# A change to a kernel

A Trainium2 kernel in raw Bass. Each change is traced through the code before it is run; then its result is given, and at the end why.

## The inputs

From the reference program:

~~~python
kernel_name = 'mk_xattn_ffn_d1_seqx_r4_9fed02'
~~~

The reference program's inputs, by name, type and shape:

~~~text
x: float32 [2, 1024, 256]
ctx_1024: float32 [2, 77, 256]
L0_xattn_Wq: float32 [256, 512]
L0_xattn_Wk: float32 [256, 512]
L0_xattn_Wv: float32 [256, 512]
L0_xattn_Wo: float32 [512, 256]
L0_xattn_bo: float32 [256]
L0_ffn_Wg: float32 [16, 256]
L0_ffn_We_gate: float32 [16, 128, 256]
L0_ffn_We_up: float32 [16, 128, 256]
L0_ffn_We_down: float32 [16, 256, 128]
L0_ffn_Ws_gate: float32 [512, 256]
L0_ffn_Ws_up: float32 [512, 256]
L0_ffn_Ws_down: float32 [256, 512]
L0_ffn_Wsg: float32 [1, 256]
~~~

## The kernel

This version passes the check below. Parts that the changes do not touch are left out, as marked.

~~~python
from contextlib import ExitStack
import concourse.bass as bass
from concourse import mybir
ALU = mybir.AluOpType
ACT = mybir.ActivationFunctionType
AX = mybir.AxisListType.X
F32 = mybir.dt.float32
F32R = mybir.dt.float32r
BF16 = mybir.dt.bfloat16
I32 = mybir.dt.int32
U32 = mybir.dt.uint32
P = 128
BANK = 512
XS_RING = 10
# ... lines 15 to 22 left out
def build(nc, x, x_t, ctx_t, wk, wv, wq_t, wo, bo, w_router, w_expert, w_shared_in, w_shared_out, out):
    B, N, D = x.shape
    KD = D // P
    INNER = wk.shape[2]
    PAIRS = INNER // P
    M = ctx_t.shape[2] // B
    H = 2 * PAIRS
    HM = H * M
    HALF = HM // 2
    HH = H // 2
    KEYS = [min(P, HM - c) for c in range(0, HM, P)]
    KC = len(KEYS)
    SCALE = float(INNER // H) ** -0.5
    TB = N // P
    T = B * TB
    E = w_expert.shape[0]
    EW = w_expert.shape[2]
    NR = w_router.shape[1]
    SJ = w_shared_out.shape[0] // P
    SHID = SJ * P
    G4 = 4
    GT = G4 * P
    SG = 2
    ST = SG * P
    NG = T // SG
    NG_FIRST = 5
    TG = T // G4
# ... lines 50 to 65 stand in the diff
            return ctx.enter_context(nc.sbuf_tensor(name, shape, dt))
        def psum(name, shape):
# ... lines 68 to 73 left out
        with ExitStack() as early:
# ... lines 75 to 84 left out
            ws_raw = early_sb("ws_raw", [P, KD * 2 * SHID + SJ * D])
            g_low = early_sb("g_low", [P, B, KD, HM], F32R)
            filler = early_sb("filler", [P, D])
        low = sb("low", [P, KD * T * P + SJ * D], F32R)
        hs = sb("hs", [P, 2, 2, SJ, ST], F32R)
# ... lines 90 to 98 stand in the diff
        stats = sb("stats", [P, T, 6])
        moments1 = sb("moments1", [P, T, 2])
# ... lines 101 to 114 left out
        srec = sb("srec", [P, 2, H])
        probs = sb("probs", [P, 2, HM])
# ... lines 117 to 123 stand in the diff
        oh = sb("oh", [P, 2, R8, E])
        slot = sb("slot", [P, R8, E])
        slots = sb("slots", [P, 2, R8, E])
        top1 = sb("top1", [P, R8])
        top2 = sb("top2", [P, R8])
        pick = sb("pick", [P, R8])
        picked = sb("picked", [P, T, E], BF16)
        picked_before = sb("picked_before", [P, E], BF16)
        earlier = sb("earlier", [P, P], BF16)
# ... lines 133 to 139 left out
        counts = sb("counts", [1, E])
# ... lines 141 to 157 left out
        quad = psum("quad", [P, 2, 2, BANK])
        turned = psum("turned", [P, 2, BANK])
# ... lines 160 to 165 stand in the diff
        x2t_low = low[:, 0:KD * T * P].rearrange("p (k c) -> p k c", k=KD)
        wso_low = low[:, KD * T * P:].rearrange("p (j d) -> p j d", j=SJ)
        x2t, wr, wsi, wso = (x2t_high, x2t_low), (wr_high, wr_low), (wsi_high, wsi_low), (wso_high, wso_low)
# ... lines 169 to 172 left out
        for c in range(0, NI + SJ * D, SPLIT):
# ... lines 174 to 177 left out
        ws_slices.insert(0, tuple(w[:, :, :].rearrange("p k n -> p (k n)") for w in (wr_sb, wr_high, wr_low)))
# ... lines 179 to 197 left out
        names = """kv_w_in wv_in wq_in wo_in bo_in wr_in ws_in we_in rows_filled filler_set blocks_cleared
            ident_cleared ident_set kt_in_ps kt_set vt_in_ps vt_set g_in_ps g_high_set g_set vo_in_ps vo_set bo_set
            dve_link pool_link consts_set
# ... lines 201 to 208 stand in the diff
        S = {n: sem(n) for n in names}
        x_in = [sem(f"x_in{c}") for c in range(T // G4)]
        scattered = [[sem(f"scattered{g}_{c}") for c in range(2)] for g in range(TG)]
        xt_in = [sem(f"xt_in{c}") for c in range(TG)]
        xs_in = [sem(f"xs_in{c}") for c in range(XS_RING)]
        ys_sent = [sem(f"ys_sent{c}") for c in range(YS_RING)]
        results_in = [[sem(f"{c}_in{q}") for c in ("first", "second")] for q in range(T // G4)]
        def g_ps(n):
            return quad[:, min(n, 1), :, :] if n < 2 * KD - 1 else result[:, :, :]
        def vt_ps(j):
            return (turned if j < 2 else result)[:, j % 2, 0:B * M]
        def vo_ps(n):
            return (turned[:, 0, 0:D], turned[:, 1, 0:D], result[:, 0, 0:D])[n % 3]
        def shared_bank(n):
            m, last = n - NG_FIRST * SJ, (ET - 1) % 2
            if m < 0:
                return quad[:, n % 4 // 2, n % 2, :]
            return (turned[:, 1 - last, :], turned[:, last, :], quad[:, 0, 1 - last, :], quad[:, 0, last, :],
                    quad[:, 1, last, :], quad[:, 1, 1 - last, :])[m % 6]
        def out_bank(t):
            return turned[:, t % 2, :] if t >= T - SG else result[:, t % 2, :]
# ... lines 230 to 234 left out
        def _(sp):
            sp.dma_start(wk_sb[:, :, :], wk).then_inc(S["kv_w_in"], 16)
            sp.dma_start(wqt_sb[:, :, :], wq_t).then_inc(S["wq_in"], 16)
            sp.dma_start(wv_sb[:, :, :], wv).then_inc(S["wv_in"], 16)
            def load_xt(c):
                sp.dma_start(rows0[:, c * G4:(c + 1) * G4, 0:D], x_t[:, c * G4:(c + 1) * G4, :]).then_inc(xt_in[c], 16)
            load_xt(0)
            sp.dma_start(wo_sb[:, :, :], wo).then_inc(S["wo_in"], 16)
            sp.wait_ge(S["bo_cleared"], 1)
            sp.dma_start(bo_rows[0:M, :], bo.unsqueeze(0).to_broadcast([M, D])).then_inc(S["bo_in"], 16)
            for c in range(1, T // G4):
# ... lines 246 to 252 stand in the diff
            const_rows = xs_dram[CONST0:, :].rearrange("(n p) d -> p n d", p=P)
            sp.dma_start(const_rows[:, :, 0:D], filler[:, :].unsqueeze(1).to_broadcast([P, CONST_BLOCKS, D])).then_inc(S["rows_filled"], 16)
            sp.dma_start(const_rows[:, :, D:XW], spare[:, :, :]).then_inc(S["rows_filled"], 16)
            sp.wait_ge(S["pads_known"], 1)
            for e0 in range(0, E, 4):
                rows_after = [sp.value_load(pad_row[0:1, e:e + 1], min_val=0, max_val=CONST0) for e in range(e0, e0 + 4)]
                for e, row in zip(range(e0, e0 + 4), rows_after):
                    block_row = CONST0 + (E - 1 + e) * P
                    sp.dma_start(xs_dram[bass.ds(row, P), :], xs_dram[block_row:block_row + P, :]).then_inc(S["padded"], 16)
            def row_of(t):
                return sp.value_load(tile_row[0:1, t:t + 1], min_val=0, max_val=CONST0 + (E - 2) * P)
            def load(t, row):
                sp.dma_start(xs[:, t % XS_RING, :], xs_dram[bass.ds(row, P), :]).then_inc(xs_in[t % XS_RING], 16)
            sp.wait_ge(S["experts_set"], 2)
            ahead = [row_of(t) for t in range(4)]
            for g in range(TG):
                for c in range(2):
                    sp.wait_ge(scattered[g][c], 16 * G4)
            sp.wait_ge(S["padded"], 16 * E)
            for t in range(ET):
                if t >= XS_RING:
                    sp.wait_ge(S["xst_in_ps"], t - XS_RING + 1)
                    sp.wait_ge(S["kept"], t - XS_RING + 1)
# ... lines 276 to 278 left out
            for slot in range(YS_RING):
                sp.wait_ge(ys_sent[slot], 16 * len(range(slot, ET, YS_RING)))
            for q in range(T // G4):
                for c, buf in enumerate((first, second)):
                    sp.dma_start(buf[:, q * G4:(q + 1) * G4, :],
# ... lines 284 to 286 left out
            for q in range(TG - 1):
                sp.wait_ge(S["combined"], q + 1)
                b, tb = q * G4 // TB, q * G4 % TB
                sp.dma_start(out_rows[:, b, tb:tb + G4, :], x_all[:, q * G4:(q + 1) * G4, :]).then_inc(S["out_stored"], 16)
            sp.wait_ge(S["combined"], TG)
            last_stores = ((T - 4, 2), (T - 2, 1), (T - 1, 1))
            for t, size in last_stores:
                sp.wait_ge(S["shared_added"], t + size)
                b, tb = t // TB, t % TB
                sp.dma_start(out_rows[:, b, tb:tb + size, :], x_all[:, t:t + size, :]).then_inc(S["out_stored"], 16)
            sp.wait_ge(S["out_stored"], 16 * (TG - 1 + len(last_stores)))
        @block.gpsimd
        def _(pool):
# ... lines 300 to 306 left out
            pool.memset(ident[:, :], 0.0).then_inc(S["ident_cleared"], 1)
            pool.memset(bo_rows[:, :], 0.0).then_inc(S["bo_cleared"], 1)
            pool.memset(filler[:, :], 0.0).then_inc(S["filler_set"], 1)
            linked(pool.memset(spare[:, :, :], 0.0))
            pool.iota(spare[:, :, 0].bitcast(I32), pattern=[[P, CONST_BLOCKS]], base=2 * T * P, channel_multiplier=1).then_inc(S["filler_set"], 1)
# ... lines 312 to 317 stand in the diff
            linked(pool.iota(rows0[:, :, D].bitcast(I32), pattern=[[1, T]], base=0, channel_multiplier=T))
            linked(pool.iota(rank_first[:, :], pattern=[[-1, E]], base=E, channel_multiplier=0,
# ... lines 320 to 339 left out
            def rstd(t):
                pool.wait_ge(S["var2_set"], t + 1)
                pool.tensor_tensor(rstd2[:, t:t + 1], var2[:, t:t + 1], exponent[:, :], ALU.pow).then_inc(S["rstd2_set"], 1)
                pool.wait_ge(S["rstd2_set"], t + 1)
                pool.tensor_tensor(offset2[:, t:t + 1], minus_mean[:, t:t + 1], rstd2[:, t:t + 1],
                                   ALU.mult).then_inc(S["offset2_set"], 1)
# ... lines 346 to 370 left out
            def stamp_first(r):
                batch = slice(r * R8, (r + 1) * R8)
                pool.wait_ge(S["weights_set"], 2 * (r + 1))
                pool.tensor_copy(rows0[:, batch, D + 1], w12[:, 0, batch]).then_inc(S["stamped"], 1)
                pool.wait_ge(S["pos_set"], r + 1)
                pool.wait_ge(S["stamped"], 5 * r + 1)
            def stamp_second(g):
                group = slice(g * G4, (g + 1) * G4)
                pool.wait_ge(scattered[g][0], 16 * G4)
                pool.iota(rows0[:, group, D].bitcast(I32), pattern=[[1, G4]], base=T * P + g * G4,
                          channel_multiplier=T).then_inc(S["stamped"], 1)
                pool.tensor_copy(rows0[:, group, D + 1], w12[:, 1, group]).then_inc(S["stamped"], 1)
                r, h = g * G4 // R8, g % (R8 // G4)
                pool.wait_ge(S["stamped"], 5 * r + 1 + 2 * (h + 1))
            def scatter(g, c, part=range(G4)):
                for t in range(g * G4 + part[0], g * G4 + part[-1] + 1):
                    pool.indirect_dma_start(xs_dram, bass.IndirectOffsetOnAxis(pos[:, c, t:t + 1], 0),
                                            rows0[:, t, :], None).then_inc(scattered[g][c], 16)
            def step(t):
                if t + 4 < T:
# ... lines 391 to 402 stand in the diff
                    rstd_first(2 + t // G4, 2 * G4 + t - 1, 2 * G4 + t + 3)
# ... lines 404 to 412 stand in the diff
            scatter(1, 1)
            stamp_first(1)
            scatter(2, 0)
            scatter(3, 0)
            stamp_second(2)
            scatter(2, 1)
            stamp_second(3)
            scatter(3, 1)
# ... lines 421 to 425 left out
        def _(pe):
            mm, transpose = nc.tensor.matmul, nc.tensor.transpose
            def kv_t(w, ps_of, ready):
                for j in range(PAIRS):
                    for k in range(KD):
                        last = mm(ps_of(j), w[:, k, j * P:(j + 1) * P], ctx_sb[:, k, :],
                                  start=(k == 0), stop=(k == KD - 1))
                    last.then_inc(ready, 1)
            def fold_q(n):
# ... lines 435 to 439 left out
                for j in range(PAIRS):
                    c = (j % 2) * 2 * M
                    last = mm(g_ps(n)[:, j // 2, c:c + 2 * M], wqt_sb[:, j, k * P:(k + 1) * P],
                              kt_sb[:, j, b, :, :].rearrange("p a m -> p (a m)"), start=True, stop=True)
                last.then_inc(S["g_in_ps"], 1)
            def fold_o(b, slices=range(KC)):
                for c in slices:
# ... lines 447 to 452 left out
                    for j in pairs:
                        last = mm(vo_ps(n)[0:KEYS[c], :], vt_sb[:, j, b, c * P:c * P + KEYS[c]], wo_sb[:, j, :],
                                  start=(j == pairs[0]), stop=(j == pairs[-1]))
                    last.then_inc(S["vo_in_ps"], 1)
            def scores(t):
# ... lines 458 to 460 left out
                for half in range(2):
                    for k in range(KD):
                        for a, b in PASSES:
                            last = mm(quad[:, t % 2, half, 0:HALF], xt[a][:, t % 2, k, :],
                                      gk[b][:, t // TB, k, half * HALF:(half + 1) * HALF],
                                      start=(k == 0 and (a, b) == PASSES[0]), stop=(k == KD - 1 and (a, b) == PASSES[-1]))
                last.then_inc(S["scores_in_ps"], 1)
            def turn_probs(t):
                pe.wait_ge(S["probs_set"], t + 1)
                if t >= 1:
                    pe.wait_ge(S["pt_set"], t)
                for c in range(KC):
                    last = transpose(turned_flat[0:KEYS[c], c * P:(c + 1) * P], probs[:, t % 2, c * P:c * P + KEYS[c]], ident[:, :])
                last.then_inc(S["pt_in_ps"], 1)
            def attend(t):
                pe.wait_ge(S["pt_set"], t + 1)
                if t >= 1:
                    pe.wait_ge(S["x2_set"], t)
                for c in range(KC):
                    last = mm(result_x, pt_sb[0:KEYS[c], c, :], vo_sb[0:KEYS[c], t // TB, c, :],
                              start=(c == 0), stop=(c == KC - 1))
                last.then_inc(S["attn_in_ps"], 1)
            def turn_xn2(t):
                pe.wait_ge(S["xn2_set"], t + 1)
                if t >= 1:
                    pe.wait_ge(S["x2t_low_set"], t)
                for k in range(KD):
                    last = transpose(result[:, 1, k * P:(k + 1) * P], rows0[:, t, k * P:(k + 1) * P], ident[:, :])
                last.then_inc(S["xn2t_in_ps"], 1)
            pe.wait_ge(S["warm_set"], 1)
            for n in range(WARM):
                mm(result[:, 1, 0:P], warm_sb[:, :], warm_sb[:, :], start=True, stop=True)
            pe.wait_ge(S["kv_w_in"], 32)
            kv_t(wk_sb, lambda j: quad[:, j // 2, j % 2, 0:B * M], S["kt_in_ps"])
# ... lines 495 to 511 left out
            pe.wait_ge(S["g_set"], B * KD)
            fold_o(1)
# ... lines 514 to 529 stand in the diff
                if r >= 1:
                    pe.wait_ge(S["before_set"], r)
                out3 = at.rearrange("p (t e) -> p t e", e=E)
                mm(at, earlier[:, :], picked[:, r * R8:(r + 1) * R8, :].rearrange("p t e -> p (t e)"), start=True, stop=False)
                if r >= 1:
                    mm(out3, ones[:, :], picked_before[:, :].unsqueeze(1).to_broadcast([P, R8, E]), start=False, stop=False)
                for n in range(R8 - 1):
                    later = R8 - 1 - n
                    last = mm(out3[:, n + 1:, :], ones[:, :], picked[:, r * R8 + n, :].unsqueeze(1).to_broadcast([P, later, E]),
                              start=False, stop=(n == R8 - 2))
                last.then_inc(S["ranks_in_ps"], 1)
            def count(at):
                r = TR - 1
                pe.wait_ge(S["picked_set"], r + 1)
                pe.wait_ge(S["before_set"], r)
# ... lines 545 to 563 stand in the diff
                    shared_in(0, (0,))
                if t == T - 2:
# ... lines 566 to 582 stand in the diff
                for j in slices:
                    n = g * SJ + j
                    m, last_tile = n - NG_FIRST * SJ, ET - 1
                    if 4 <= n and m < 0:
                        pe.wait_ge(S["hp_set"], n - 3)
                    if 0 <= m < 2:
                        pe.wait_ge(S["xst_set"], last_tile + m)
                    if 2 <= m < 4:
                        pe.wait_ge(S["eh_set"], last_tile + m - 2)
                    if 4 <= m < 6:
                        pe.wait_ge(S["eht_set"], ET)
                    if 6 <= m:
                        pe.wait_ge(S["hp_set"], n - 5)
                    for half in range(2):
                        c = half * SHID + j * P
                        for k in range(KD):
                            for a, b in PASSES:
                                last = mm(shared_bank(n)[:, half * ST:(half + 1) * ST], wsi[a][:, k, c:c + P],
                                          x2t[b][:, k, g * ST:(g + 1) * ST],
                                          start=(k == 0 and (a, b) == PASSES[0]), stop=(k == KD - 1 and (a, b) == PASSES[-1]))
                    last.then_inc(S["shared_in_ps"], 1)
            def shared_out(g):
                pe.wait_ge(S["hs_set"], (g + 1) * SJ)
                for t in range(SG):
                    n = g * SG + t
                    if 2 <= n < T - SG:
                        pe.wait_ge(S["shared_added"], n - 1)
                    for j in range(SJ):
                        for a, b in PASSES:
                            last = mm(out_bank(n)[:, 0:D], hs[:, g % 2, a, j, t * P:(t + 1) * P], wso[b][:, j, :],
                                      start=(j == 0 and (a, b) == PASSES[0]), stop=(j == SJ - 1 and (a, b) == PASSES[-1]))
# ... lines 614 to 638 stand in the diff
            def weights_at(t):
                return pe.value_load(expert_off[0:1, t:t + 1], min_val=0, max_val=(E - 1) * EW)
            def turn_xs(t):
                pe.wait_ge(xs_in[t % XS_RING], (t // XS_RING + 1) * 16)
                for k in range(KD):
                    last = transpose(turned[:, t % 2, k * P:(k + 1) * P], xs[:, t % XS_RING, k * P:(k + 1) * P], ident[:, :])
                last.then_inc(S["xst_in_ps"], 1)
            def expert_in(t, off):
                pe.wait_ge(S["xst_set"], t + 1)
                for k in range(KD):
                    last = mm(quad[:, 0, t % 2, 0:2 * P], xst[:, t % 2, k, :], we_flat[:, bass.ds(off + k * 2 * P, 2 * P)],
                              start=(k == 0), stop=(k == KD - 1))
                last.then_inc(S["gu_in_ps"], 1)
            def turn_h(t):
                pe.wait_ge(S["eh_set"], t + 1)
                transpose(quad[:, 1, t % 2, 0:P], eh[:, t % 2, :], ident[:, :]).then_inc(S["eht_in_ps"], 1)
            def expert_out(t, off):
# ... lines 656 to 658 left out
                mm(result[:, t % 2, 0:D], eht[:, t % 2, :], we_flat[:, bass.ds(off + KD * 2 * P, D)],
                   start=True, stop=True).then_inc(S["y_in_ps"], 1)
            pe.wait_ge(S["experts_set"], 2)
# ... lines 662 to 668 left out
            pe.wait_ge(S["shared_added"], NG_FIRST * SG)
            for t in range(ET):
# ... lines 671 to 677 left out
                if t >= ET - 2:
                    shared_in(NG_FIRST, (t - ET + 2,))
# ... lines 680 to 687 left out
        def _(act):
            copy = nc.scalar.copy
# ... lines 690 to 706 left out
            def xt_out(t):
# ... lines 708 to 711 left out
                copy(xt_high[:, t % 2, :, :].rearrange("p k c -> p (k c)"), rows0[:, t, 0:D]).then_inc(S["xt_high_set"], 1)
            def vo_out(n):
                act.wait_ge(S["vo_in_ps"], n + 1)
                b, c = n // KC, n % KC
                copy(vo_sb[0:KEYS[c], b, c, :], vo_ps(n)[0:KEYS[c], :]).then_inc(S["vo_set"], 1)
# ... lines 717 to 739 left out
            def pt_out(t):
                act.wait_ge(S["pt_in_ps"], t + 1)
                copy(pt_sb[:, 0:KC - 1, :].rearrange("p c k -> p (c k)"), turned[:, 0, :])
                copy(pt_sb[0:KEYS[-1], KC - 1, :], turned[0:KEYS[-1], 1, 0:P]).then_inc(S["pt_set"], 1)
            def xn2t_out(t):
                act.wait_ge(S["xn2t_in_ps"], t + 1)
                copy(x2t_high[:, :, bass.ds(t * P, P)],
                     result[:, 1, 0:KD * P].rearrange("p (k c) -> p k c", k=KD)).then_inc(S["xn2t_set"], 1)
            def apply2(t):
# ... lines 749 to 759 stand in the diff
                                     scale=0.5).then_inc(S["side_set"], 1)
            def load_expert_weights(n):
                if n == 0:
                    act.wait_ge(S["scores_in_ps"], T)
                    act.wait_ge(S["ws_split"], len(ws_slices))
                    act.wait_ge(S["rows_filled"], 32)
                share = slice(n * (E // WE_PARTS), (n + 1) * (E // WE_PARTS))
                act.dma_start(we_sb[:, share, :], w_expert.rearrange("e p n -> p e n")[:, share, :]).then_inc(S["we_in"], 16)
            def step(t):
                pt_out(t)
                if t + 2 < T:
# ... lines 771 to 787 stand in the diff
                    for n in SPLITS[t]:
                        split_high(n)
            def split_high(n):
                raw, high, _ = ws_slices[n]
                if n == 0:
# ... lines 793 to 800 stand in the diff
                    act.wait_ge(S["hp_set"], n - 1)
                nc.scalar.activation(sg[:, n % 2, :], shared_bank(n)[:, 0:ST], ACT.Silu).then_inc(S["silu_set"], 1)
            def hs_high(n):
                g, j = n // SJ, n % SJ
                act.wait_ge(S["hp_set"], n + 1)
                if g >= 2:
                    act.wait_ge(S["down_in_ps"], (g - 1) * SG)
                copy(hs[:, g % 2, HIGH, j, :], hp[:, n % 2, :]).then_inc(S["hs_high_set"], 1)
# ... lines 809 to 830 stand in the diff
                act.wait_ge(S["xst_in_ps"], t + 1)
                if t >= 2:
                    act.wait_ge(S["gu_in_ps"], t - 1)
                copy(xst[:, t % 2, :, :].rearrange("p k c -> p (k c)"), turned[:, t % 2, 0:D]).then_inc(S["xst_set"], 1)
            def expert_silu(t):
# ... lines 836 to 838 left out
                nc.scalar.activation(esg[:, t % 2, :], quad[:, 0, t % 2, 0:P], ACT.Silu).then_inc(S["esg_set"], 1)
            def y_out(t):
# ... lines 841 to 844 left out
                nc.scalar.activation(ys[:, t % YS_RING, :], result[:, t % 2, 0:D], ACT.Copy,
# ... lines 846 to 851 left out
            for t in range(ET):
# ... lines 853 to 857 left out
                if t == ET - 2:
                    shared_silu(NG_FIRST * SJ)
            for n in range(NG_FIRST * SJ + 1, NG * SJ):
                shared_next(n)
            hs_high(NG * SJ - 1)
        @block.vector
        def _(dve):
# ... lines 865 to 875 left out
            for j in range(PAIRS):
                dve.wait_ge(S["kt_in_ps"], j + 1)
                for a in range(2):
                    q = slice(a * P // 2, (a + 1) * P // 2)
                    v.tensor_copy(kt_sb[q, j, :, a, :],
                                  quad[q, j // 2, j % 2, 0:B * M].rearrange("p (b m) -> p b m", b=B)).then_inc(S["kt_set"], 1)
# ... lines 882 to 950 left out
            def residual(t):
                dve.wait_ge(S["attn_in_ps"], t + 1)
                v.tensor_tensor(x_all[:, t, :], result_x, x_all[:, t, :], ALU.add).then_inc(S["x2_set"], 1)
            def norm2_stats(t):
                dve.wait_ge(S["x2_set"], t + 1)
                v.bn_stats(stats2[:, :], x_all[:, t, :]).then_inc(S["stats2_set"], 1)
# ... lines 957 to 963 left out
            def x2t_rest(t):
                dve.wait_ge(S["xn2t_set"], t + 1)
# ... lines 966 to 975 stand in the diff
                return slice(r * R8, (r + 1) * R8)
            def best_of(l, top):
                linked(v.tensor_reduce(top, l, AX, ALU.max))
                linked(v.tensor_tensor(eq[:, :, :], l, te(top), ALU.is_equal))
                marked(v.tensor_tensor(eq[:, :, :], eq[:, :, :], rank_first[:, :].unsqueeze(1).to_broadcast([P, R8, E]), ALU.mult))
            def first_of_best(c):
                wait_marked()
                linked(v.tensor_reduce(pick[:, :], eq[:, :, :], AX, ALU.max))
                linked(v.tensor_tensor(oh[:, c, :, :], eq[:, :, :], te(pick[:, :]), ALU.is_equal))
# ... lines 985 to 991 stand in the diff
                marked(v.scalar_tensor_tensor(lg2[:, :, :], oh[:, 0, :, :], MASKED, lg[:, batch(r), 0:E], ALU.mult, ALU.add))
# ... lines 993 to 995 left out
            def choose_second(r):
                first_of_best(1)
                v.tensor_tensor(picked[:, batch(r), :], oh[:, 0, :, :], oh[:, 1, :, :], ALU.add).then_inc(S["picked_set"], 1)
                v.tensor_tensor(gap[:, batch(r)], top2[:, :], top1[:, :], ALU.subtract).then_inc(S["gaps_set"], 1)
            def count_before(r):
                dve.wait_ge(S["picked_set"], r + 1)
                with nc.allow_low_precision(reason="counts up to 16 are exact in bfloat16"):
                    v.tensor_reduce(picked_before[:, :], picked[:, batch(r), :].rearrange("p t e -> p e t"), AX,
                                    ALU.add).then_inc(S["before_set"], 1)
            def weights(r):
                dve.wait_ge(S["side_set"], r + 1)
                v.tensor_scalar(w12[:, 0, batch(r)], side[:, batch(r)], -0.5, 0.5, ALU.mult, ALU.add).then_inc(S["weights_set"], 1)
                v.tensor_scalar(w12[:, 1, batch(r)], side[:, batch(r)], 0.5, 0.5, ALU.mult, ALU.add).then_inc(S["weights_set"], 1)
            def add_regions(r, at):
                dve.wait_ge(S["ranks_in_ps"], r + 1)
                v.tensor_tensor(slot[:, :, :], at.rearrange("p (t e) -> p t e", e=E),
                                region_row[:, :].unsqueeze(1).to_broadcast([P, R8, E]), ALU.add).then_inc(S["ranked"], 1)
            def positions(r):
                dve.wait_ge(S["ranked"], r + 1)
# ... lines 1015 to 1042 stand in the diff
                    sums(t + 2)
                if second:
# ... lines 1045 to 1056 stand in the diff
                    norm1_var(2 * G4 + t - 1, 2 * G4 + t + 3, norm1_stats(2 * G4 + t + 1, 2 * G4 + t + 3))
            def hs_product(n):
                dve.wait_ge(S["silu_set"], n + 1)
                if n >= 2:
                    dve.wait_ge(S["hs_high_set"], n - 1)
                    dve.wait_ge(S["hs_set"], n - 1)
                v.tensor_tensor(hp[:, n % 2, :], sg[:, n % 2, :], shared_bank(n)[:, ST:2 * ST],
                                ALU.mult).then_inc(S["hp_set"], 1)
            def hs_rest(n):
                g, j = n // SJ, n % SJ
# ... lines 1067 to 1071 left out
            def shared_h(n):
                hs_product(n)
                hs_rest(n - 1)
            def add_shared(t):
                dve.wait_ge(S["down_in_ps"], t + 1)
                v.scalar_tensor_tensor(x_all[:, t, :], out_bank(t)[:, 0:D], sgate[:, t:t + 1],
# ... lines 1078 to 1108 stand in the diff
            marked(v.tensor_tensor(steps[:, :, 0:T], counts[:, :].unsqueeze(2).to_broadcast([1, E, T]),
                                   step_rows[:, :].unsqueeze(1).to_broadcast([1, E, T]), ALU.is_gt))
            shared_h(9)
# ... lines 1112 to 1115 left out
            shared_h(10)
            wait_marked()
            linked(v.tensor_reduce(tiles_until[:, :], steps[:, :, :], AX, ALU.add))
            shared_h(11)
# ... lines 1120 to 1123 left out
            shared_h(12)
            wait_marked()
            marked(v.tensor_reduce(ewf[:, :], past[:, :, :], AX, ALU.add))
            shared_h(13)
            wait_marked()
            marked(v.tensor_tensor(past[:, :, :], past[:, :, :], skip[:, :].unsqueeze(1).to_broadcast([1, ET, E]), ALU.mult))
            shared_h(14)
            wait_marked()
            linked(v.tensor_scalar(ewf[:, :], ewf[:, :], float(E - 1), float(EW), ALU.min, ALU.mult))
            v.tensor_copy(expert_off[:, :], ewf[:, :]).then_inc(S["experts_set"], 1)
            marked(v.tensor_reduce(rowf[:, :], past[:, :, :], AX, ALU.add))
            shared_h(15)
            wait_marked()
            v.tensor_tensor(tile_row[:, :], rowf[:, :], tile_first[:, :], ALU.add).then_inc(S["experts_set"], 1)
            add_shared(4)
            add_shared(5)
            for g in range(4, NG_FIRST):
                for n in range(g * SJ, (g + 1) * SJ):
                    shared_h(n)
                for t in range((g - 1) * SG, g * SG):
                    add_shared(t)
            hs_rest(NG_FIRST * SJ - 1)
            for t in range((NG_FIRST - 1) * SG, NG_FIRST * SG):
# ... lines 1147 to 1150 left out
            def expert_h(t):
# ... lines 1152 to 1154 left out
                v.tensor_tensor(eh[:, t % 2, :], esg[:, t % 2, :], quad[:, 0, t % 2, P:2 * P], ALU.mult).then_inc(S["eh_set"], 1)
            def eht_out(t):
# ... lines 1157 to 1159 left out
                v.tensor_copy(eht[:, t % 2, :], quad[:, 1, t % 2, 0:P]).then_inc(S["eht_set"], 1)
# ... lines 1161 to 1171 left out
            def add_choices(q):
# ... lines 1173 to 1179 left out
                v.tensor_tensor(x_all[:, group, :], x_all[:, group, :], second[:, group, :], ALU.add).then_inc(S["combined"], 1)
# ... lines 1181 to 1197 left out
            dve.wait_ge(S["combined"], TG)
            for t in range(T - 4, T):
                add_shared(t)
def kernel(**inputs):
# ... lines 1202 to 1206 left out
    B, N, D = x.shape
    M = c.shape[1]
    gate, up, down = a["L0_ffn_We_gate"], a["L0_ffn_We_up"], a["L0_ffn_We_down"]
    E, HID, _ = gate.shape
    KD = D // P
# ... lines 1212 to 1239 left out
~~~

## The check

Each version is built for the chip and then run in the instruction-level simulator with its race detector on. The run must end, and the outputs must be finite and agree with the reference within bounds. A version can fail by a data race, a semaphore race, a deadlock, NaN or inf, wrong values, a read of memory that it has not written, or a refusal by the build. The simulator fills memory that was never written with NaN and refuses most reads of bytes that still belong to an earlier tile.

## Change 1, to the kernel above

~~~diff
--- before.py
+++ after.py
@@ -50,16 +50,14 @@
     R8 = 8
     TR = T // R8
     ET = 2 * T + E - 1
-    SCORE_W = NR + 1
     XW = D + 4
     REGION = T * P + P
     CONST0 = E * REGION
     CONST_BLOCKS = 2 * E - 1
     xs_dram = nc.dram_tensor("tokens_by_expert", (CONST0 + CONST_BLOCKS * P, XW), F32, kind="Internal").ap()
     results_dram = nc.dram_tensor("results", ((2 * T + CONST_BLOCKS) * P, D), F32, kind="Internal").ap()
-    LOGITS_AT = (6, 10)
-    TURNED_AT = (7, 11)
-    RANKS_AT = T - 2
+    ROUTE_AT = R8 + 2
+    LOGIT_W = 18
     WARM = 56
     with ExitStack() as ctx:
         def sb(name, shape, dt=F32):
@@ -90,9 +88,9 @@
         wsi_low = sb("wsi_low", [P, KD, 2 * SHID], F32R)
         expert_bufs = sb("expert_bufs", [P, B * KD * HM + B * KC * D])
         we_sb = sb("we_sb", [P, E, EW])
-        wr_sb = sb("wr_sb", [P, KD, NR])
-        wr_high = sb("wr_high", [P, KD, NR], F32R)
-        wr_low = sb("wr_low", [P, KD, NR], F32R)
+        wr_sb = sb("wr_sb", [P, KD, LOGIT_W])
+        wr_high = sb("wr_high", [P, KD, LOGIT_W], F32R)
+        wr_low = sb("wr_low", [P, KD, LOGIT_W], F32R)
         wsi_high = sb("wsi_high", [P, KD, 2 * SHID], F32R)
         wso_high = sb("wso_high", [P, SJ, D], F32R)
         ident = sb("ident", [P, P])
@@ -117,7 +115,6 @@
         pt_sb = sb("pt_sb", [P, KC, P])
         sg = sb("sg", [P, 2, ST])
         hp = sb("hp", [P, 2, ST])
-        lt_sb = sb("lt", [NR, GT])
         lg = sb("lg", [P, T, NR])
         lg2 = sb("lg2", [P, R8, E])
         eq = sb("eq", [P, R8, E])
@@ -160,6 +157,9 @@
         result = psum("result", [P, 2, BANK])
         turned_flat = turned[:, :, :].rearrange("p a n -> p (a n)")
         result_x = result[:, 0, 0:D]
+        logits_ps = result[:, 1, D:D + R8 * LOGIT_W].rearrange("p (t n) -> p t n", t=R8)
+        ranks_ps = (quad[:, 1, 1, 0:R8 * E], turned[:, 1, P:P + R8 * E])
+        counts_ps = turned[:, 1, 3 * P:3 * P + E]
         vt_sb = vt_all[:, :].rearrange("p (j b c) -> p j b c", j=PAIRS, b=B)
         we_flat = we_sb[:, :, :].rearrange("p e n -> p (e n)")
         second = we_flat[:, 0:T * D].rearrange("p (t d) -> p t d", t=T)
@@ -201,8 +201,8 @@
             var1_set rstd1_set wq_mean_set wq_set xt_high_set xt_set scores_in_ps max_found shifted exps_set summed recip_set probs_set
             pt_in_ps pt_set attn_in_ps x2_set stats2_set moments2_set var2_set rstd2_set offset2_set
             xn2_set xn2t_in_ps xn2t_set
-            lt_in_ps lt_set logits_in_ps lg_set picked_set before_set ranks_in_ps ranked gaps_set side_set weights_set
-            pos_set tgate_set counted pads_known padded experts_set stamped bo_cleared
+            logits_in_ps lg_set picked_set before_set ranks_in_ps ranked gaps_set side_set weights_set
+            pos_set tgate_set counted pads_known padded experts_set stamped bo_cleared wr_cleared
             ws_high_set ws_split x2t_low_set shared_in_ps silu_set hp_set hs_high_set hs_set down_in_ps shared_added
             xst_in_ps xst_set gu_in_ps esg_set eh_set eht_in_ps eht_set y_in_ps ys_set kept
             first_added combined out_stored warm_set""".split()
@@ -246,7 +246,8 @@
                 b, tb = c * G4 // TB, c * G4 % TB
                 sp.dma_start(x_all[:, c * G4:(c + 1) * G4, :], rows(x)[:, b, tb:tb + G4, :]).then_inc(x_in[c], 16)
                 load_xt(c)
-            sp.dma_start(wr_sb[:, :, :], w_router.rearrange("(k p) n -> p k n", p=P)).then_inc(S["wr_in"], 16)
+            sp.wait_ge(S["wr_cleared"], 1)
+            sp.dma_start(wr_sb[:, :, 0:NR], w_router.rearrange("(k p) n -> p k n", p=P)).then_inc(S["wr_in"], 16)
             sp.dma_start(ws_raw[:, 0:NI].rearrange("p (k n) -> p k n", k=KD), w_shared_in.rearrange("(k p) n -> p k n", p=P)).then_inc(S["ws_in"], 16)
             sp.dma_start(ws_raw[:, NI:].rearrange("p (j n) -> p j n", j=SJ), w_shared_out.rearrange("(j p) n -> p j n", p=P)).then_inc(S["ws_in"], 16)
             sp.wait_ge(S["filler_set"], 2)
@@ -312,6 +313,7 @@
             pool.wait_ge(S["ident_cleared"], 1)
             pool.affine_select(out=ident[:, :], in_=ident[:, :], compare_op=ALU.not_equal, fill=1.0, base=0,
                                pattern=[[-1, P]], channel_multiplier=1).then_inc(S["ident_set"], 1)
+            pool.memset(wr_sb[:, :, :], 0.0).then_inc(S["wr_cleared"], 1)
             pool.memset(vt_all[:, :], 0.0).then_inc(S["blocks_cleared"], 1)
             linked(pool.memset(exponent[:, :], RSQRT))
             linked(pool.memset(rows0[:, :, D:XW], 0.0))
@@ -391,12 +393,6 @@
                     xt_rest(t + 4)
                 if t + 2 < T:
                     normalize(t + 2, t % 2)
-                if t == T - 1:
-                    pool.wait_ge(S["rows_filled"], 32)
-                    stamp_first(0)
-                    scatter(0, 0, range(0, 3))
-                if t == T:
-                    scatter(0, 0, range(3, G4))
                 if 1 <= t:
                     rstd(t - 1)
                 if t in (1, 5):
@@ -404,9 +400,18 @@
                 if t < SPLIT_STEPS:
                     for n in SPLITS[t]:
                         split_low(n)
-            for t in range(T + 1):
+            for t in range(T - 2):
                 step(t)
-            scatter(1, 0)
+            pool.wait_ge(S["rows_filled"], 32)
+            stamp_first(0)
+            scatter(0, 0, range(0, 2))
+            rstd(T - 3)
+            scatter(0, 0, range(2, G4))
+            scatter(1, 0, range(0, 1))
+            rstd(T - 2)
+            scatter(1, 0, range(1, 3))
+            rstd(T - 1)
+            scatter(1, 0, range(3, G4))
             stamp_second(0)
             scatter(0, 1)
             stamp_second(1)
@@ -514,16 +519,12 @@
             scores(2)
             pe.wait_ge(S["vo_set"], B * (KC - 1))
             pe.wait_ge(S["bo_set"], B)
-            def logits(g, bank):
+            def logits(t):
+                pe.wait_ge(S["x2t_low_set"], t + 1)
                 for k in range(KD):
                     for a, b in PASSES:
-                        last = mm(bank[0:NR, :], wr[a][:, k, :], x2t[b][:, k, g * GT:(g + 1) * GT],
+                        last = mm(logits_ps[:, t % R8, :], x2t[a][:, k, t * P:(t + 1) * P], wr[b][:, k, :],
                                   start=(k == 0 and (a, b) == PASSES[0]), stop=(k == KD - 1 and (a, b) == PASSES[-1]))
-                last.then_inc(S["lt_in_ps"], 1)
-            def turn_logits(g, bank):
-                pe.wait_ge(S["lt_set"], g + 1)
-                for n in range(G4):
-                    last = transpose(bank[:, n * SCORE_W:n * SCORE_W + NR], lt_sb[:, n * P:(n + 1) * P], ident[0:NR, 0:NR])
                 last.then_inc(S["logits_in_ps"], 1)
             def ranks(r, at):
                 pe.wait_ge(S["picked_set"], r + 1)
@@ -545,19 +546,14 @@
                 mm(at, ones[:, :], picked_before[:, :], start=True, stop=False)
                 for n in range(R8):
                     mm(at, ones[:, :], picked[:, r * R8 + n, :], start=False, stop=(n == R8 - 1))
-            result_1 = result[:, 1, :]
             def step(t):
                 turn_probs(t)
                 if t + 3 < T:
                     scores(t + 3)
-                if t in LOGITS_AT or t in TURNED_AT:
-                    pe.wait_ge(S["x2t_low_set"], t - 2)
-                if t == 6:
+                if t == 3:
                     pe.wait_ge(S["ws_split"], 1)
-                if t in LOGITS_AT:
-                    logits(LOGITS_AT.index(t), result_1)
-                if t in TURNED_AT:
-                    turn_logits(TURNED_AT.index(t), result_1)
+                if t == ROUTE_AT:
+                    logits(t - 3)
                 if t == T - 3:
                     pe.wait_ge(S["ws_split"], len(ws_slices))
                     pe.wait_ge(S["shifted"], T - 1)
@@ -566,17 +562,16 @@
                     shared_in(0, (1,))
                 if t == T - 1:
                     pe.wait_ge(S["shifted"], T)
-                    pe.wait_ge(S["x2t_low_set"], T - G4)
-                    logits(2, quad[:, 1, 0, :])
+                    shared_in(0, (2,))
                 attend(t)
-                if t in LOGITS_AT:
-                    pe.wait_ge(S["lt_set"], LOGITS_AT.index(t) + 1)
-                if t in TURNED_AT:
-                    pe.wait_ge(S["lg_set"], TURNED_AT.index(t) + 1)
-                if t == RANKS_AT:
+                if t >= 3 and t != ROUTE_AT:
+                    logits(t - 3)
+                if t == T - 3:
                     pe.wait_ge(S["consts_set"], 1)
                     pe.wait_ge(S["shifted"], T)
-                    ranks(0, quad[:, 1, 1, 0:R8 * E])
+                    ranks(0, ranks_ps[0])
+                if t == ROUTE_AT:
+                    pe.wait_ge(S["lg_set"], 1)
                 if t >= 2:
                     turn_xn2(t - 2)
             def shared_in(g, slices=range(SJ)):
@@ -614,25 +609,25 @@
                     last.then_inc(S["down_in_ps"], 1)
             for t in range(T):
                 step(t)
-            pe.wait_ge(S["lt_set"], TG - 1)
-            shared_in(0, (2,))
-            turn_xn2(T - 2)
-            pe.wait_ge(S["pt_set"], T)
-            turn_logits(TG - 2, turned[:, 1, :])
             pe.wait_ge(S["ranked"], 1)
             shared_in(0, (3,))
+            logits(T - 3)
+            turn_xn2(T - 2)
+            shared_in(1, (0,))
+            logits(T - 2)
             turn_xn2(T - 1)
-            pe.wait_ge(S["x2t_low_set"], T)
-            logits(TG - 1, turned[:, 0, :])
-            shared_in(1, (0,))
-            pe.wait_ge(S["lg_set"], TG - 1)
-            turn_logits(TG - 1, turned[:, 1, :])
-            shared_in(1, (1, 2, 3))
+            shared_in(1, (1,))
+            logits(T - 1)
+            shared_in(1, (2, 3))
+            pe.wait_ge(S["lg_set"], TR)
             shared_out(0)
-            pe.wait_ge(S["lg_set"], TG)
-            count(turned[:, 1, 3 * P:3 * P + E])
-            ranks(TR - 1, turned[:, 1, P:P + R8 * E])
-            for g in range(2, NG_FIRST):
+            shared_in(2, (0,))
+            pe.wait_ge(S["pt_set"], T)
+            count(counts_ps)
+            ranks(TR - 1, ranks_ps[1])
+            shared_in(2, range(1, SJ))
+            shared_out(1)
+            for g in range(3, NG_FIRST):
                 shared_in(g)
                 shared_out(g - 1)
             shared_out(NG_FIRST - 1)
@@ -749,11 +744,10 @@
                 act.wait_ge(S["offset2_set"], t + 1)
                 nc.scalar.activation(rows0[:, t, 0:D], x_all[:, t, :], ACT.Identity, bias=offset2[:, t:t + 1],
                                      scale=rstd2[:, t:t + 1]).then_inc(S["xn2_set"], 1)
-            def logits_out(g, bank):
-                act.wait_ge(S["lt_in_ps"], g + 1)
-                if g >= 1:
-                    act.wait_ge(S["logits_in_ps"], g)
-                copy(lt_sb[:, :], bank[0:NR, :]).then_inc(S["lt_set"], 1)
+            def logits_out(r):
+                batch = slice(r * R8, (r + 1) * R8)
+                act.wait_ge(S["logits_in_ps"], (r + 1) * R8)
+                copy(lg[:, batch, :], logits_ps[:, :, 0:NR]).then_inc(S["lg_set"], 1)
             def gap_tanh(r):
                 act.wait_ge(S["gaps_set"], r + 1)
                 nc.scalar.activation(side[:, r * R8:(r + 1) * R8], gap[:, r * R8:(r + 1) * R8], ACT.Tanh,
@@ -771,17 +765,20 @@
                     exps(t + 2)
                 if t + 4 < T:
                     xt_out(t + 4)
-                if t in LOGITS_AT:
-                    logits_out(LOGITS_AT.index(t), result[:, 1, :])
-                if t == T - 1:
-                    logits_out(TG - 2, quad[:, 1, 0, :])
                 if t >= 2:
                     apply2(t - 2)
                 if t >= T - 3:
                     load_expert_weights(t - T + 3)
+                if t == ROUTE_AT:
+                    logits_out(0)
+                if t == T - 2:
+                    shared_silu(0)
+                if t == T - 1:
+                    shared_silu(1)
+                    hs_high(0)
                 if t >= 2:
                     xn2t_out(t - 2)
-                if t == RANKS_AT:
+                if t == T - 3:
                     gap_tanh(0)
                     nc.scalar.activation(silu_seed[:, :], exponent[:, :], ACT.Silu)
                 if t < SPLIT_STEPS:
@@ -793,8 +790,6 @@
                     act.wait_ge(S["ws_in"], 32)
                     act.wait_ge(S["wr_in"], 16)
                 copy(high, raw).then_inc(S["ws_high_set"], 1)
-            for t in range(T):
-                step(t)
             def shared_silu(n):
                 act.wait_ge(S["shared_in_ps"], n + 1)
                 if n >= 2:
@@ -809,22 +804,23 @@
             def shared_next(n):
                 shared_silu(n)
                 hs_high(n - 1)
+            for t in range(T):
+                step(t)
             apply2(T - 2)
             load_expert_weights(3)
-            shared_silu(0)
+            shared_next(2)
             xn2t_out(T - 2)
+            shared_next(3)
             apply2(T - 1)
             xn2t_out(T - 1)
-            shared_next(1)
-            shared_next(2)
-            logits_out(TG - 1, turned[:, 0, :])
-            shared_next(3)
-            act.wait_ge(S["lg_set"], TG)
+            shared_next(4)
+            logits_out(1)
+            shared_next(5)
+            act.wait_ge(S["lg_set"], TR)
             nc.scalar.activation(tgate[:, :], lg[:, :, E], ACT.Tanh, scale=0.5).then_inc(S["tgate_set"], 1)
-            shared_next(4)
-            shared_next(5)
+            shared_next(6)
             gap_tanh(TR - 1)
-            for n in range(6, NG_FIRST * SJ):
+            for n in range(7, NG_FIRST * SJ):
                 shared_next(n)
             hs_high(NG_FIRST * SJ - 1)
             def xst_out(t):
@@ -966,10 +962,6 @@
                 tile = bass.ds(t * P, P)
                 v.tensor_tensor(x2t_low[:, :, tile], result[:, 1, 0:KD * P].rearrange("p (k c) -> p k c", k=KD),
                                 x2t_high[:, :, tile].bitcast(F32), ALU.subtract).then_inc(S["x2t_low_set"], 1)
-            def logits_read(g, bank):
-                dve.wait_ge(S["logits_in_ps"], g + 1)
-                v.tensor_copy(lg[:, g * G4:(g + 1) * G4, :],
-                              bank[:, 0:G4 * SCORE_W].rearrange("p (t n) -> p t n", n=SCORE_W)[:, :, 0:NR]).then_inc(S["lg_set"], 1)
             def te(z):
                 return z.unsqueeze(2).to_broadcast([P, R8, E])
             def batch(r):
@@ -985,7 +977,7 @@
             def best(r):
                 if r == 0:
                     dve.wait_ge(S["consts_set"], 1)
-                dve.wait_ge(S["lg_set"], (r + 1) * (R8 // G4))
+                dve.wait_ge(S["lg_set"], r + 1)
                 best_of(lg[:, batch(r), 0:E], top1[:, :])
             def choose_first(r):
                 first_of_best(0)
@@ -1015,28 +1007,25 @@
                 linked(v.tensor_tensor(slots[:, :, :, :], oh[:, :, :, :], slot[:, :, :].unsqueeze(1).to_broadcast([P, 2, R8, E]), ALU.mult))
                 with nc.allow_low_precision(reason="one term of each sum is a whole number, the others are zero"):
                     v.tensor_reduce(pos[:, :, batch(r)], slots[:, :, :, :], AX, ALU.add).then_inc(S["pos_set"], 1)
-            result_1 = result[:, 1, :]
             def step(t):
                 softmax = t + 2 < T
                 second = 1 <= t <= T
-                if t == T - 1:
-                    weights(0)
+                if second:
+                    residual(t - 1)
+                if t == ROUTE_AT:
+                    x2t_rest(t - 3)
                 if softmax:
                     maxima(t + 2)
                     shift(t + 2)
                 if second:
-                    residual(t - 1)
-                if 3 <= t:
+                    norm2_stats(t - 1)
+                if 3 <= t and t != ROUTE_AT:
                     x2t_rest(t - 3)
-                if t == RANKS_AT - 2:
-                    best(0)
-                if t == RANKS_AT - 1:
+                if t == ROUTE_AT + 1:
                     choose_first(0)
-                if t == RANKS_AT:
                     second_best(0)
+                if t == ROUTE_AT + 2:
                     choose_second(0)
-                if second:
-                    norm2_stats(t - 1)
                 if second:
                     norm2_moments(t - 1)
                 if softmax:
@@ -1045,12 +1034,17 @@
                     norm2_var(t - 1)
                 if softmax:
                     invert(t + 2)
-                if t in TURNED_AT:
-                    logits_read(TURNED_AT.index(t), result_1)
-                if t == RANKS_AT:
+                if t == ROUTE_AT:
+                    best(0)
+                if t == T - 3:
+                    add_regions(0, ranks_ps[0])
+                    positions(0)
+                    weights(0)
+                if t == T - 2:
                     count_before(0)
-                    add_regions(0, quad[:, 1, 1, 0:R8 * E])
-                    positions(0)
+                    hs_product(0)
+                if t == T - 1:
+                    shared_h(1)
                 if t in (0, 4):
                     norm1_stats(2 * G4 + t, 2 * G4 + t + 2)
                 if t in (1, 5):
@@ -1078,31 +1072,27 @@
                                        x_all[:, t, :], ALU.mult, ALU.add).then_inc(S["shared_added"], 1)
             for t in range(T + 1):
                 step(t)
-            logits_read(TG - 2, turned[:, 1, :])
+            shared_h(2)
             x2t_rest(T - 2)
-            hs_product(0)
+            shared_h(3)
             x2t_rest(T - 1)
-            shared_h(1)
-            shared_h(2)
-            logits_read(TG - 1, turned[:, 1, :])
+            shared_h(4)
             best(1)
             choose_first(1)
-            shared_h(3)
+            shared_h(5)
             second_best(1)
-            shared_h(4)
+            shared_h(6)
             choose_second(1)
-            shared_h(5)
             dve.wait_ge(S["tgate_set"], 1)
             linked(v.tensor_scalar(sgate[:, :], tgate[:, :], 0.5, 0.5, ALU.mult, ALU.add))
-            shared_h(6)
+            shared_h(7)
             weights(1)
-            add_regions(1, turned[:, 1, P:P + R8 * E])
+            add_regions(1, ranks_ps[1])
             dve.wait_ge(S["ranks_in_ps"], TR)
-            v.tensor_copy(counts[:, :], turned[0:1, 1, 3 * P:3 * P + E]).then_inc(S["counted"], 1)
+            v.tensor_copy(counts[:, :], counts_ps[0:1, :]).then_inc(S["counted"], 1)
             dve.wait_ge(S["counted"], 1)
             v.tensor_tensor(pad_row[:, :], counts[:, :], region_row[0:1, :], ALU.add).then_inc(S["pads_known"], 1)
             positions(1)
-            shared_h(7)
             add_shared(0)
             add_shared(1)
             shared_h(8)
~~~

### Trace

1. The diff, hunk by hunk.
- Constants: `SCORE_W`, `LOGITS_AT`, `TURNED_AT`, `RANKS_AT` go; `ROUTE_AT = R8 + 2` = 10 and `LOGIT_W = 18` come.
- SBUF: `wr_sb`, `wr_high`, `wr_low` widen to 18 columns; `lt_sb` goes.
- PSUM views: `logits_ps` in `result` bank 1 from column D; `ranks_ps` in `quad[:,1,1]` and `turned[:,1]`; `counts_ps` in `turned[:,1]`.
- Semaphores: `lt_in_ps`, `lt_set` go; `wr_cleared` comes.
- SP: waits for `wr_cleared`, then fills `wr_sb[:, :, 0:NR]`.
- Pool: new memset of `wr_sb`; loop shortened to T-2; the first scatters interleave with `rstd(T-3..T-1)`.
- PE: logits per tile, tokens on the output partitions, no transposes; ranks(0) at T-3; tail reordered.
- ACT: `logits_out(r)` copies to `lg`; shared silu starts at T-2; gap tanh at T-3.
- DVE: `logits_read` goes; residual first; routing at 10 to 13; shared products begin at T-2.

2. Shapes. The explicit `shared_h`/`add_shared` sequence with `NG_FIRST = 5` and `TG-1` = 3 old groups fits T = 16, TR = 2. `lg[:, :, E]` makes NR at least E+1. With the apparent NR = 17, D = 256, `logits_ps` is columns 256..399 of bank 1, inside 512, and the transposes use 0..255. SBUF shrinks: `lt_sb` frees 2 KiB, the pads add tens of bytes.

3. Pad columns: who writes 17? `pool.memset(wr_sb[:, :, :], 0.0).then_inc(S["wr_cleared"], 1)`, then SP waits for it and the DMA fills 0..16. `act.wait_ge(S["wr_in"], 16)` orders the split behind both, and the flattened slice carries the zeros into `wr_high`. Can this wait block? The printed pool lines just before it wait only for semaphores that pool raises itself, `ident_cleared` among them. Closed.

4. Accumulation in bank 1. `logits(t)` starts with `start=` at k = 0, which clears written bits of the whole bank. The Trainium skill's PSUM page says bits are cleared, not data. Each group ends inside one call, so no open group is cut; finished logits and transposes keep their data. The swap of operands gives x2t.T @ wr, [128 tokens, 18]; the (a, b) pairs now name x2t first, the reverse of before. Does this lose a pass? The dominant high-high term is symmetric; the PASSES list is left out, but a three-term split is symmetric too.

5. Bank collision on `result` bank 1. `logits(t)` waits `S["x2t_low_set"], t + 1`: the DVE has read transpose t, and it waited for ACT's read (`xn2t_set`). The next transpose, `turn_xn2(t+1)`, is issued after these matmuls, so no reader is active. At step 10: logits(7), attend(10) in bank 0, then `pe.wait_ge(S["lg_set"], 1)` before turn_xn2(8). ACT reads after `logits_in_ps` >= 8. For the second batch, logits(15) brings 16, ACT copies, and PE waits `lg_set` >= 2 before `shared_out(0)` writes `result`; the intervening `shared_in(1,(2,3))` is in `quad`. Closed.

6. Deadlock in the loop, middle trip t = 10. DVE: residual(9) needs attend(9); x2t_rest(7) needs xn2t_out(7) of ACT step 9. PE logits(7) then goes. ACT: pt_out(10), exps(12) from DVE's shift(12), apply2(8), logits_out(0), xn2t_out(8). DVE's `best(0)` at the step's end gets `lg_set`. No back edge. First trips: step 3 PE waits `ws_split` >= 1 rather than at 6. That needs slice 0 scheduled before ACT step 3's end, since ACT's split follows xn2t_out(1), which follows PE step 3. `SPLITS` is left out; slice 0 is inserted first, so an early step is likely but not shown.

7. Is a split lost by the shorter pool loop? PE step 13 waits for every split before attend(13), while pool step 14 would need `rstd(13)` from attend(13). So SPLIT_STEPS is at most 14 in code that ran, and steps 0..13 remain. rstd(13), (14), (15) are issued by hand. Closed.

8. Step 11 to 13 routing. choose_first(0), second_best(0) at 11, choose_second(0) at 12, giving `picked_set` = 1. Step 13: PE ranks(0) into `quad[:,1,1]` waits `shifted` 16, from DVE shift(15) in step 13, which needs scores(15) from PE step 12. DVE add_regions(0) waits ranks, then positions, then weights(0) waits ACT's gap_tanh(0), after xn2t_out(11), after PE turn_xn2(11). None of these needs DVE step 14. The body of `second_best` is left out; it now follows directly on a `marked` write of `lg2`.

9. Pool after step 13: stamp_first(0) needs `weights_set` 2 and `pos_set` 1, both DVE step 13. Scatter parts: group 0 is 2+2 and group 1 is 1+2+1 tiles, 64 each, matching `16 * G4`. `stamped` runs 1, 3, 5, 6 as awaited. Are rows 0..7 complete? apply2(7) is ACT step 9, before logits_out(0), on which `pos_set` rests. Closed.

10. `hs` is allocated after the early stack closes, so it may share bytes with `ws_raw`, `g_low`, `filler`. hs_high(0) now runs at ACT step 15. At step 13 ACT already waited `scores_in_ps` 16, `ws_split` full and `rows_filled` 32, covering PE, pool and DMA readers. DVE's hs_rest(0) follows it as its `hs_high_set` consumer, though those lines are left out.

11. Steps 14 to 16. ACT 14 shared_silu(0) uses PE 13's slice 0; DVE 14 hs_product(0); ACT 15 silu(1) and hs_high(0) need `hp_set` 1; DVE 15 shared_h(1). ACT 15 apply2(13) needs rstd(13), var from DVE 14. PE 15 shared_in(0,(2,)) fills `quad[:,1,0]` after `shifted` 16.

12. Tail. PE: ranked 1 guards slice 3 in `quad[:,1,1]`. logits(13), turn_xn2(14), slice 4 (`hp_set` 1), logits(14) needs DVE's x2t_rest(14) after shared_h(2); silu(2) needs slice 2 and `hp_set` 1. turn_xn2(15), slice 5 (`hp_set` 2), logits(15) after shared_h(3). Slices 6, 7 need `hp_set` 3, 4. shared_out(0) needs `hs_set` 4, reached in shared_h(4), before best(1). Slice 8 needs `hp_set` 5. count needs choose_second(1) after shared_h(6), whose silu(6) needs slice 6. gap_tanh(1) stands between shared_next(6) and shared_next(7), and DVE's shared_h(7) precedes weights(1). shared_out(1) needs hs_rest(7) in shared_h(8), after add_shared(0) and (1), which it also waits for. No cycle.

13. `turned[:,1]`: `pe.wait_ge(S["pt_set"], T)` precedes count and ranks; count is finished before ranks' start clears bits, and only ranks signals, in PE order. `lg` batches are disjoint.

14. Weighing: no printed line fails. The riskiest new access is logits in the bank the transposes share, closed by the `x2t_low_set` and `lg_set` waits. What remains is the earlier `ws_split` wait at step 3, which hangs on an unseen schedule. The forecast is a pass.

Verdict before the run: it passes the check (chance of passing: 82 in 100).

### Result

The version passed the check. It also gave the right result on a Trainium2 chip.

## Why change 1 passed

A near version failed with a data race:

~~~text
PsumBankConflict: PSUM bank conflict (core 0): Activation READ(result) and the earlier PE WRITE(result) both use PSUM bank 7, partitions 0-31, and nothing orders them: the earlier instruction is PE instruction #626 and engine Activation is only synchronized with PE instructions through #620.
Prior Instruction I-2373 :  PE Matmult out=[dt.float32@result_set+858:[[1024, 128], [1, 18]]] in=[dt.float32r@wr_high_set+18:[[36, 128], [1, 18]], dt.float32r@low_set+3712:[[5120, 128], [1, 128]]] start_tensor_calc=False stop_tensor_calc=True tile_size=(128, 128) tile_position=(0, 0)  update:S[logits_in_ps]++1
[cut]
~~~

From that version to this one:

~~~diff
--- before.py
+++ after.py
@@ -612,9 +612,9 @@
             pe.wait_ge(S["ranked"], 1)
             shared_in(0, (3,))
+            logits(T - 3)
             turn_xn2(T - 2)
-            logits(T - 3)
             shared_in(1, (0,))
+            logits(T - 2)
             turn_xn2(T - 1)
-            logits(T - 2)
             shared_in(1, (1,))
             logits(T - 1)
~~~

The risk lies in `logits_ps = result[:, 1, D:D + R8 * LOGIT_W]`, which shares a PSUM bank with the transposes of `turn_xn2`. ACT's `xn2t_out` and DVE's `x2t_rest` read that bank.

`pe.wait_ge(S["x2t_low_set"], t + 1)` in `logits(t)` shows that transpose t has been read. It says nothing of transpose t+1. The order on PE protects that one: in the tail `logits(T - 3)` precedes `turn_xn2(T - 2)`, so ACT's wait on `xn2t_in_ps` also covers those matmuls. The Trainium skill's TensorE page states that matmuls complete in program order. The loop keeps the same order, `logits(t - 3)` before `turn_xn2(t - 2)`.

The near version issued `turn_xn2(T - 2)` first. Its message names a write at offset 858 = 512 + 256 + 5 × 18, so tile 5 or 13; the operand at `low_set+3712`, 2048 + 13 × 128, makes it tile 13, or `logits(T - 3)`. PE #626 lies six instructions past #620, the last that ACT had waited for, which fits one `logits` call of two k slices and three passes. The reader's instruction is cut; it is likely `xn2t_out(T - 2)`. The second swap has the same shape; it was not run alone.

The deciding rule, from the skill's PSUM page and the message, is that two engines must be ordered per bank and quadrant, even at disjoint columns.

The trace in hindsight. The forecast was right. Step 5 decided it: it names the wait and also that the next transpose "is issued after these matmuls", the order whose reversal broke the near version. The closing step names only the waits, but step 5 holds the full reason. One detail is off, in step 11: only `hs_high(0)` waits for `hp_set` 1, while `shared_silu(1)` waits for no `hp_set`, since that wait stands under `if n >= 2:`. Nothing rests on it.

Step 6 left open whether `SPLITS` puts slice 0 early enough for the `ws_split` wait at step 3; the run ended, so it does. Step 4 guessed a three-term symmetric split: the six PE instructions from #621 to #626 fit three passes over two k slices, and the values agreed. Step 8 rested on the partly left-out `second_best`, and step 10 on left-out `hs_rest` lines and a guessed overlap. Step 2's D = 256 and NR = 17 were inferred; the offset 858 fits D = 256.

To carry over. When matmul results are moved into a PSUM bank that also holds transposes read by other engines, check both that the last transpose has been read and that the next is issued only after those matmuls. A wait on the earlier tile's read does not cover a transpose already issued for the next tile.
